# A change to a kernel

A Trainium2 kernel in raw Bass. Each change is traced through the code before it is run; then its result is given, and at the end why.

## The inputs

From the reference program:

~~~python
kernel_name = 'mk_prb_d2_jaxref_r4_d24a75'
~~~

The reference program's inputs, by name, type and shape:

~~~text
L0_attn_x: float32 [2, 2048, 256]
L0_attn_Wq: float32 [256, 256]
L0_attn_bq: float32 [256]
L0_attn_Wk: float32 [256, 256]
L0_attn_bk: float32 [256]
L0_attn_Wv: float32 [256, 256]
L0_attn_bv: float32 [256]
L0_attn_gamma: float32 [256]
L0_attn_beta: float32 [256]
L0_ffn_Wr: float32 [256, 8]
L0_ffn_br: float32 [8]
L0_ffn_W1: float32 [8, 256, 256]
L0_ffn_b1: float32 [8, 256]
L0_ffn_W2: float32 [8, 256, 256]
L0_ffn_b2: float32 [8, 256]
L1_attn_w_qkv: float32 [256, 768]
L1_attn_w_proj: float32 [256, 256]
L1_ffn_router_weight: float32 [16, 256]
L1_ffn_e_bias: float32 [16]
L1_ffn_gate_w: float32 [16, 128, 256]
L1_ffn_up_w: float32 [16, 128, 256]
L1_ffn_down_w: float32 [16, 256, 128]
L1_ffn_sh_gate_w: float32 [256, 256]
L1_ffn_sh_up_w: float32 [256, 256]
L1_ffn_sh_down_w: float32 [256, 256]
~~~

## The kernel

This version passes the check below. Parts that the changes do not touch are left out, as marked.

~~~python
from contextlib import ExitStack
import concourse.bass as bass
from concourse import mybir
P = 128
ALU = mybir.AluOpType
ACT = mybir.ActivationFunctionType
AX = mybir.AxisListType
F32 = mybir.dt.float32
BF16 = mybir.dt.bfloat16
I32 = mybir.dt.int32
U32 = mybir.dt.uint32
class Steps:
    def __init__(self, eng, sem, base=0):
        self.eng, self.sem, self.base, self.n = eng, sem, base, 0
    def __call__(self, ins):
        self.n += 1
        ins.then_inc(self.sem, 1)
        self.eng.wait_ge(self.sem, self.base + self.n)
def set_identity(nc, pool, ident, id0, id_ok):
    nc.gpsimd.memset(ident[:], 0.0).then_inc(id0, 1)
    pool.wait_ge(id0, 1)
    nc.gpsimd.affine_select(out=ident[:], in_=ident[:], compare_op=ALU.not_equal, fill=1.0, base=0,
                            pattern=[[-1, P]], channel_multiplier=1).then_inc(id_ok, 1)
class Lanes:
    def __init__(self, eng, sem, lanes, base=0):
        self.eng, self.sem, self.base, self.n = eng, sem, base, 0
        self.last = [0] * lanes
# ... lines 28 to 31 left out
        self.last[lane] = self.n
    def join(self, lane):
        if self.last[lane]:
            self.eng.wait_ge(self.sem, self.base + self.last[lane])
def staggered(eng, count, depth, stages, turn=2):
# ... lines 37 to 47 left out
def wait(eng, sem, value):
    if not (isinstance(value, int) and value <= 0):
        eng.wait_ge(sem, value)
# ... lines 51 to 70 left out
    for l, _ in each:
# ... lines 72 to 86 left out
    for l, _, _, _ in each:
# ... lines 88 to 108 left out
def norm_exact(nc, x_dram, xn_dram, mask_dram, kbias_dram, load_ahead, B, T, C, ctx):
    G = 2
    TG = T // G
    sb = lambda name, shape, dt=F32: ctx.enter_context(nc.sbuf_tensor(name, shape, dt))
    sem = lambda name: nc.alloc_semaphore(name=name)
# ... lines 114 to 117 left out
    q0 = sb("ln_q0", [P, 4, C])
# ... lines 119 to 127 left out
    SUM, NM, VAR, ROOT, REC, NSH, NSL, ZS, MASK = range(9)
# ... lines 129 to 145 left out
    with nc.Block() as block:
# ... lines 147 to 166 left out
        def _(act):
            act.wait_ge(mean_ok, 1)
            for t in range(TG):
                nc.scalar.activation(c[:, t, :], x[:, t, :], ACT.Identity, bias=st[:, NM, t:t + 1],
                                     scale=1.0).then_inc(centred, 1)
            for i, g in enumerate((1, 0)):
# ... lines 173 to 177 left out
            for t in range(T):
# ... lines 179 to 181 left out
                nc.scalar.activation(q0[:, t % 4, :], c[:, t, :], ACT.Copy,
                                     scale=st[:, REC, t:t + 1]).then_inc(quot_ok, 1)
        @block.gpsimd
        def _(pool):
# ... lines 186 to 188 left out
            for t in range(T):
                pool.wait_ge(hi_ok, t + 1)
                nc.gpsimd.tensor_tensor(lo[:, t % 4, :], q0[:, t % 4, :], hi[:, t % 4, :],
# ... lines 192 to 198 left out
        def _(dve):
# ... lines 200 to 203 left out
            for g in range(G):
# ... lines 205 to 207 left out
                ts(st[:, NM, half[g]], st[:, SUM, half[g]], -1.0 / C, None, ALU.mult).then_inc(mean_ok, 1)
            dve.wait_ge(mean_ok, G)
            for t in range(TG, T):
                ts(c[:, t, :], x[:, t, :], st[:, NM, t:t + 1], None, ALU.add).then_inc(centred_v, 1)
# ... lines 212 to 231 left out
            for t0 in range(0, T, 2):
                pair = [(i, t0 + i, (t0 + i) % 4) for i in range(2)]
                for i, t, b in pair:
                    dve.wait_ge(quot_ok, t + 1)
                    ts(hi[:, b, :].bitcast(I32), q0[:, b, :].bitcast(I32), -4096, None,
# ... lines 237 to 242 left out
                for part, root in ((lo, NSH), (hi, NSL), (lo, NSL)):
                    for i, t, b in pair:
                        lanes(i, stt, rem[:, b, :], part[:, b, :], st[:, root, t:t + 1], rem[:, b, :], ALU.mult, ALU.add)
                for i, t, b in pair:
                    lanes.join(i)
                    stt(x[:, t, :], rem[:, b, :], st[:, REC, t:t + 1], q0[:, b, :], ALU.mult,
# ... lines 249 to 254 left out
def first_weights(nc, w, C, E, ctx):
    K = C // P
    sb = lambda name, shape: ctx.enter_context(nc.sbuf_tensor(name, shape, F32))
# ... lines 258 to 262 left out
    w_in = nc.alloc_semaphore(name="b_w_in")
    def load(eng):
        eng.dma_start(wr[:], w["Wr"].rearrange("(k p) e -> p k e", p=P)).then_inc(w_in, 16)
        eng.dma_start(br[:], w["br"].unsqueeze(0)).then_inc(w_in, 16)
        for dst, name in ((wq, "Wq"), (wk, "Wk"), (wv, "Wv")):
            eng.dma_start(dst[:], w[name].rearrange("(k p) n -> p k n", p=P)).then_inc(w_in, 16)
        for dst, name in ((bq, "bq"), (bk, "bk")):
            eng.dma_start(dst[:], w[name].rearrange("(k p) -> p k", p=P),
                          allow_slow_non_contiguous=True).then_inc(w_in, 16)
        eng.dma_start(bv[:], w["bv"].unsqueeze(0).to_broadcast([P, C])).then_inc(w_in, 16)
    return (wq, wk, wv, bq, bk, bv, wr, br, w_in), load
def project_and_ffn(nc, xn_dram, w, shared, qs_dram, ks_dram, vs_dram, ffn_dram, B, T, C, HEADS, HV, ctx):
    sb = lambda name, shape, dt=F32: ctx.enter_context(nc.sbuf_tensor(name, shape, dt))
    ps = lambda name, shape, dt=F32: ctx.enter_context(nc.psum_tensor(name, shape, dt))
    sem = lambda name: nc.alloc_semaphore(name=name)
    K = C // P
    CH = 512
    TT = CH // P
    NCH = T // CH
    D = C // HEADS
    E = w["Wr"].shape[1]
    SLOTS = 2
    NQ = vs_dram.shape[0] // B
    HQ = HEADS // NQ
# ... lines 287 to 339 left out
    tiles_of = lambda u, s: bass.ds((u + s * NCH) * TT, TT)
    xn_t = xn_dram.rearrange("(n p) c -> p n c", p=P)
    ffn_t = ffn_dram.rearrange("(n p) c -> p n c", p=P)
    with nc.Block() as block:
        @block.sync
        def _(sp):
# ... lines 346 to 349 left out
            for b in range(B):
                for s in range(SLOTS):
                    e = sp.value_load(idx[0:1, b, s:s + 1], min_val=0, max_val=E - 1)
                    n = b * SLOTS + s
                    sp.dma_start(w1[:, n], w["W1"][bass.ds(e, 1)].rearrange("o (k p) n -> p (o k) n", p=P)).then_inc(exp_in, 16)
                    sp.dma_start(w2[:, n], w["W2"][bass.ds(e, 1)].rearrange("o (k p) n -> p (o k) n", p=P)).then_inc(exp_in, 16)
                    sp.dma_start(b1[:, n], w["b1"][bass.ds(e, 1)].rearrange("o (k p) -> p (o k)", p=P),
                                 allow_slow_non_contiguous=True).then_inc(exp_in, 16)
                    sp.dma_start(b2[:, n], w["b2"][bass.ds(e, 1)].to_broadcast([P, C])).then_inc(exp_in, 16)
            def store(c, u, s):
                for i in range(4):
                    sp.wait_ge(parts_ok, c * 4 + (i + 1))
                    dst = (qs_dram, ks_dram)[i // 2]
                    m = i % 2
                    hi, mid, lo = (parts[:, i % 2, p:p + 1, :] for p in range(3))
                    dst = dst[:, :, bass.ds(u * CH, CH)][s * C + m * P:s * C + m * P + P]
                    if i < 2:
                        rows = ((0, 3, parts[:, i % 2]), (3, 2, parts[:, i % 2, 0:2]), (5, 1, hi))
                    else:
                        rows = ((0, 3, hi.to_broadcast([P, 3, CH])), (3, 2, mid.to_broadcast([P, 2, CH])), (5, 1, lo))
                    for r0, nr, src in rows:
                        sp.dma_start(dst[:, r0:r0 + nr, :], src).then_inc(parts_out[i % 2], 16)
                sp.wait_ge(va_ok, c * 2 + 2)
                for q in range(NQ):
                    sp.dma_start(vs_dram[s * NQ + q][:, bass.ds(u * TT, TT)],
                                 va[:, :, q * HQ:(q + 1) * HQ, :]).then_inc(va_out, 16)
                sp.wait_ge(fo_ok, c * 2 + 2)
                sp.dma_start(ffn_t[:, tiles_of(u, s)], fo[:, s]).then_inc(fo_out[s], 16)
            staggered(sp, N, 2, [(0, store)])
            sp.wait_ge(va_out, 16 * NQ * B * NCH)
# ... lines 380 to 383 left out
        def _(pool):
            nc.gpsimd.memset(ident[:], 0.0).then_inc(ident_a, 1)
            pool.wait_ge(ident_a, 1)
            nc.gpsimd.affine_select(out=ident[:], in_=ident[:], compare_op=ALU.not_equal, fill=1.0, base=0,
                                    pattern=[[-1, P]], channel_multiplier=1).then_inc(ident_ok, 1)
# ... lines 389 to 396 left out
        def _(pe):
# ... lines 398 to 404 left out
            def turn(n, u, s):
# ... lines 406 to 457 left out
            staggered(pe, N, 2, [(1, products), (0, turn), (1, output)])
        @block.scalar
        def _(act):
# ... lines 461 to 465 left out
            def take(c, u, s):
# ... lines 467 to 481 left out
            staggered(act, N, 2, [(1, take), (0, take_turned)])
        @block.vector
        def _(dve):
# ... lines 485 to 496 left out
            def split(c, u, s):
# ... lines 498 to 506 left out
                wait(dve, va_out, c * (16 * NQ))
# ... lines 508 to 523 left out
                    dve.wait_ge(pv_ok, c * 4 + (2 + i + 1))
                    nc.vector.scalar_tensor_tensor(fo[:, s, 2 * i:2 * i + 2, :], pv[:, i], 0.5,
                                                   b2h[:, s:s + 1, :].to_broadcast([P, 2, C]), ALU.mult,
                                                   ALU.add).then_inc(fo_ok, 1)
            staggered(dve, N, 2, [(1, split), (0, take_turned), (1, output)])
def attention(nc, qs_dram, ks_dram, vs_dram, kbias_dram, mask_dram, att_dram, B, T, C, HEADS, HV, ctx):
    sb = lambda name, shape, dt=F32: ctx.enter_context(nc.sbuf_tensor(name, shape, dt))
    ps = lambda name, shape, dt=F32: ctx.enter_context(nc.psum_tensor(name, shape, dt))
    sem = lambda name: nc.alloc_semaphore(name=name)
    D = C // HEADS
    HQ = 4
    NQ = B * HEADS // HQ
    QB = 512
    NB = T // QB
    KT = T // P
    R0, R1 = 6 * D + 1, 6 * D + 4
    NEG = -2.0 ** 32
    BF16_ONES = 0x3F803F80
    W1 = 512
    NF, NS = 3, 3
    first = []
    for hh in range(HQ):
        for qt in range(KT):
            for i, k0 in enumerate(range(0, (qt + 1) * P, W1)):
                first.append((hh, qt, k0, min(W1, (qt + 1) * P - k0), i))
    groups = []
    for qb in range(NB):
        d = 4 * qb
        for kt in range(d):
            groups.append((qb, [(kt, 0, 512, 0)]))
        groups.append((qb, [(d, 0, 512, 0)]))
# ... lines 555 to 562 stand in the diff
        steps, done, spent, passed = [], 0, 0, 0
        for g in range(NG):
            for hh in range(HQ):
                steps.append(("score", g, hh))
                if with_first and FROM <= g < TO:
                    passed += width[g]
                    due = sum(cost1) * passed / (HQ * sum(width[FROM:TO]))
                    while done < N1 and spent + cost1[done] / 2 <= due:
                        steps.append(("first", done, 0))
                        spent += cost1[done]
                        done += 1
            if with_first and g == TO:
# ... lines 575 to 599 stand in the diff
    msp = sb("c_msp", [P, HQ, 3, KT], BF16)
    mT = sb("c_mT", [6 * KT, 2, P], BF16)
    maskq = sb("c_maskq", [P, NQ, KT])
    rec = sb("c_rec", [P, 4, HQ])
    att = sb("c_att", [P, NQ, KT, HQ * D])
    pf = ps("c_pf", [P, NF, W1])
    pst = ps("c_pst", [P, NS, QB])
    po = ps("c_po", [P, QB])
    pm = ps("c_pm", [P, QB])
    qk_in = [sem(f"c_qk_in{h}") for h in range(HQ)]
    v_in = [sem(f"c_v_in{i}") for i in range(2)]
    mask_in = sem("c_mask_in")
    const_p = sem("c_const_p")
    const_v = sem("c_const_v")
    score_ok = sem("c_score_ok")
    exp_ok = sem("c_exp_ok")
    values_ok = sem("c_values_ok")
    first_ok = sem("c_first_ok")
    max_ok = sem("c_max_ok")
    split_ok = sem("c_split_ok")
    mturn_ok = sem("c_mturn_ok")
    mtake_ok = sem("c_mtake_ok")
    rows_in = sem("c_rows_in")
    take_ok = sem("c_take_ok")
    turn_ok = sem("c_turn_ok")
    att_ok = sem("c_att_ok")
# ... lines 626 to 638 stand in the diff
        @block.sync
        def _(sp):
            def load(m, s):
                for hh in range(HQ):
                    h = m * HQ + hh
                    sp.dma_start(qa[0:6 * D, s, hh, :], qs_dram[bass.ds(h * (6 * D), 6 * D)]).then_inc(qk_in[hh], 16)
                    sp.dma_start(ka[0:6 * D, s, hh, :], ks_dram[bass.ds(h * (6 * D), 6 * D)]).then_inc(qk_in[hh], 16)
                    sp.dma_start(ka[6 * D:6 * D + 1, s, hh, :],
                                 kbias_dram[bass.ds(m * HQ + hh, 1)]).then_inc(qk_in[hh], 16)
                sp.dma_start(vh[:, s], vs_dram[bass.ds(m, 1)][0]).then_inc(v_in[s], 16)
            def rows(m, s):
                sp.wait_ge(mtake_ok, m + 1)
                for hh in range(HQ):
                    r = (hh % 2) * 3 * KT
                    sp.dma_start(qa[R0:R1, s, hh, :].rearrange("c (t n) -> c t n", n=P),
                                 mT[r:r + 3 * KT, hh // 2, :]).then_inc(rows_in, 16)
            for n in range(NQ):
                b = n * HQ // HEADS
                sp.dma_start(maskq[:, n], mask_dram[:, b * KT:(b + 1) * KT]).then_inc(mask_in, 16)
            sp.wait_ge(const_v, 2)
# ... lines 659 to 690 stand in the diff
            pe.wait_ge(const_p, 2)
            pe.wait_ge(const_v, 2)
            def first_step(m, s, i):
# ... lines 694 to 709 stand in the diff
                        first_step(m, sm, a)
                    elif kind == "rows":
                        pe.wait_ge(split_ok, m + 1)
                        if n is not None:
                            pe.wait_ge(att_ok, n * NB + (NB - 1))
                        for i in range(2):
                            mm = nc.tensor.transpose(pmb[0:6 * KT, i * P:(i + 1) * P],
                                                     msp[:, 2 * i:2 * i + 2].rearrange("p h c t -> p (h c t)"), idb[:])
                        mm.then_inc(mturn_ok, 1)
                    elif kind == "score":
                        if a == 0 and hh == 0:
# ... lines 721 to 752 stand in the diff
                        mm.then_inc(turn_ok, 1)
            run(None, 0, 0, 0, prologue, 0)
            quads(pe, lambda n, s, steps, turn: run(n, beside(n, steps), s, 1 - s, steps, turn))
        @block.scalar
        def _(act):
            def body(n, s, steps, turn):
                for kind, g, hh in steps:
                    if kind != "score":
                        continue
                    u = g * HQ + hh
# ... lines 763 to 770 stand in the diff
            nc.vector.memset(qa[6 * D:].rearrange("p a b t -> p (a b t)").bitcast(U32), BF16_ONES)
            nc.vector.memset(mx[:], 0.0).then_inc(const_v, 1)
            dve.wait_ge(mask_in, 16 * NQ)
            dve.wait_ge(const_v, 2)
            tt = nc.vector.tensor_tensor
            def mask_of(n):
                return maskq[:, n] if isinstance(n, int) else maskq[:, bass.ds(n, 1)][:, 0]
            def run(n, m, s, steps):
                for kind, a, hh in steps:
# ... lines 780 to 787 stand in the diff
                        step(nc.vector.tensor_reduce(nm[:], mx[:], AX.X, ALU.max))
                        step(nc.vector.tensor_scalar(nm[:], nm[:], 0.0, -1.0, ALU.max, ALU.mult))
                        step(nc.vector.tensor_copy(msp[:, :, 0, :], nm[:]))
                        step(tt(nr[:], nm[:], msp[:, :, 0, :], ALU.subtract))
                        step(nc.vector.tensor_copy(msp[:, :, 1, :], nr[:]))
# ... lines 793 to 803 stand in the diff
                        step = Steps(dve, chain2, n * (3 * NB) + 3 * a)
                        o = pm[:].rearrange("p (t h e) -> p t h e", t=4, h=HQ)
                        step(nc.vector.tensor_scalar(rec[:], o[:, :, :, D], 1e-30, None, ALU.max))
                        step(nc.vector.reciprocal(rec[:], rec[:]))
                        qm = mask_of(n)[:, a * 4:a * 4 + 4]
                        step(tt(rec[:], rec[:], over(qm, HQ), ALU.mult))
                        dst = att[:, bass.ds(n, 1)] if not isinstance(n, int) else att[:, n:n + 1]
                        dst = dst[:, 0, a * 4:a * 4 + 4, :].rearrange("p t (h d) -> p t h d", d=D)
                        tt(dst, o[:, :, :, 0:D], rec[:].unsqueeze(3).to_broadcast([P, 4, HQ, D]),
                           ALU.mult).then_inc(att_ok, 1)
            run(None, 0, 0, prologue)
            quads(dve, lambda n, s, steps, turn: run(n, beside(n, steps), s, steps))
def join_and_project(nc, x_dram, xn_dram, att_dram, ffn_dram, gamma, beta, x1_dram, wqkv, router_w, xT, QT, KT, V1,
                     QL, KL, prob, spare, B, T, C, M, ctx):
    sb = lambda name, shape, dt=F32: ctx.enter_context(nc.sbuf_tensor(name, shape, dt))
    ps = lambda name, shape, dt=F32: ctx.enter_context(nc.psum_tensor(name, shape, dt))
    sem = lambda name: nc.alloc_semaphore(name=name)
    K, TT = C // P, 4
    CH = TT * P
    NCH = T // CH
    NQ = 4
    G = sb("d_gamma", [P, C])
    Bt = sb("d_beta", [P, C])
    ident = sb("d_ident", [P, P])
    chunk_view = lambda t: t[:].rearrange("p a b -> p (a b)").rearrange("p (s t c) -> p s t c", s=2, t=TT)
    x, ff, x1, y1 = (chunk_view(t) for t in spare)
    xn = sb("d_xn", [P, 2, TT, C])
    at = sb("d_at", [P, 2, NQ, TT, C // NQ])
    o = sb("d_o", [P, 2, TT, C])
    stats = sb("d_stats", [P, 2, TT, 6])
    mv = sb("d_mv", [P, 2, 2, TT, 2])
    va, rt, rc, nq = (sb(f"d_{n}", [P, 2, 2, TT]) for n in ("va", "rt", "rc", "nq"))
    NR, E = prob.shape[1], prob.shape[2]
    NP = C // 32
# ... lines 838 to 858 left out
    turn_ok = sem("d_turn_ok")
    x1_out = [sem(f"d_x1_out{i}") for i in range(2)]
    N, DEPTH = B * NCH, 6
    place = lambda a, u, s: a.rearrange("(n p) c -> p n c", p=P)[:, bass.ds((u + s * NCH) * TT, TT), :]
    with nc.Block() as block:
        @block.sync
        def _(sp):
# ... lines 866 to 869 left out
            def load_attention(n, u, s):
                wait(sp, o_ok, n - 1)
                sp.dma_start(xn[:, s], place(xn_dram, u, s)).then_inc(in_ok[s], 16)
                for q in range(NQ):
                    sp.dma_start(at[:, s, q], att_dram[:, s * NQ + q, bass.ds(u * TT, TT), :]).then_inc(in_ok[s], 16)
# ... lines 875 to 880 left out
        def _(pool):
# ... lines 882 to 890 left out
            def keep(n, u, s):
                pool.wait_ge(xs_ok, n + 1)
                nc.gpsimd.tensor_copy(xT[:, :, bass.ds((u + s * NCH) * CH, CH)], xs[:]).then_inc(xT_ok, 1)
            staggered(pool, N, DEPTH, [(5, keep), (1, add_beta), (1, add_experts)])
        @block.scalar
        def _(act):
            def root(i):
                def body(n, u, s):
                    act.wait_ge(var_ok[i], n + 1)
                    nc.scalar.activation(rt[:, i, s], va[:, i, s], ACT.Sqrt).then_inc(root_ok[i], 1)
                return body
            def take(n, u, s):
                act.wait_ge(turn_ok, n + 1)
# ... lines 904 to 906 left out
            def take_queries(n, u, s):
                for i in range(2):
                    act.wait_ge(pq_ok, n * 4 + (i + 1))
                    nc.scalar.activation(QT[:, s * K + i, bass.ds(u * CH, CH)], pq[:, i, :], ACT.Copy,
                                         scale=0.25).then_inc(q_ok, 1)
            def take_values(n, u, s):
                for i in range(2):
                    act.wait_ge(pv_ok, n * 2 + (i + 1))
                    dst = V1[:, s, :, bass.ds(u * TT + 2 * i, 2), :].rearrange("p q t e -> p t q e")
                    nc.scalar.copy(dst, pv[:, i].rearrange("p t (q e) -> p t q e", q=NP)).then_inc(v_ok, 1)
            def store(n, u, s):
                act.wait_ge(x1_ok, n + 1)
                act.dma_start(place(x1_dram, u, s), x1[:, s]).then_inc(x1_out[s], 16)
            staggered(act, N, DEPTH, [(5, take_queries), (2, root(1)), (0, root(0)), (2, store),
                                      (5, take_values), (4, take)])
# ... lines 922 to 924 left out
            nc.scalar.activation(prob[:], pl[:], ACT.Sigmoid).then_inc(prob_ok, 1)
        @block.tensor
        def _(pe):
            pe.wait_ge(id_ok, 1)
            def turn(n, u, s):
# ... lines 930 to 934 left out
                mm.then_inc(turn_ok, 1)
            def products(n, u, s):
# ... lines 937 to 955 left out
                for t in range(TT):
                    for k in range(K):
                        mm = nc.tensor.matmul(pl[:, bass.ds((u + s * NCH) * TT + t, 1), :][:, 0], xs[:, k, t * P:(t + 1) * P],
# ... lines 959 to 961 left out
            staggered(pe, N, DEPTH, [(4, turn), (5, products)])
        @block.vector
        def _(dve):
            dve.wait_ge(w_in, 32)
            tt, ts = nc.vector.tensor_tensor, nc.vector.tensor_scalar
            def steps(i, n, per_chunk):
# ... lines 968 to 993 left out
            def attended(n, u, s):
                step = steps(0, n, 3)
                dve.wait_ge(in_ok[s], u * 80 + 80)
                wait(dve, x1_ok, n - 1)
                ins = tt(o[:, s].rearrange("p t (q e) -> p q t e", q=NQ), at[:, s],
                         xn[:, s].rearrange("p t (q e) -> p q t e", q=NQ), ALU.add)
# ... lines 1000 to 1002 left out
            def normed_attention(n, u, s):
                normalise(steps(1, n, 5), o[:, s], o[:, s], 0, s, n).then_inc(normed, 1)
                dve.wait_ge(normed, n + 1)
                tt(o[:, s], o[:, s], G[:].unsqueeze(1).to_broadcast([P, TT, C]), ALU.mult).then_inc(gm_ok, 1)
            def sum_up(n, u, s):
# ... lines 1008 to 1013 left out
                statistics(steps(2, n, 3), x1[:, s], 1, s, 1e-5)
            def second_norm(n, u, s):
                wait(dve, turn_ok, n - 1)
                normalise(steps(3, n, 5), x1[:, s], y1[:, s], 1, s, n).then_inc(y1_ok, 1)
            def take_products(n, u, s):
                for i in range(4):
                    if i < 2:
                        dve.wait_ge(q_ok, n * 2 + (i + 1))
                        src = QT[:, s * K + i, bass.ds(u * CH, CH)]
                    else:
                        dve.wait_ge(pq_ok, n * 4 + (i + 1))
                        src = pq[:, i % 2, :]
                        nc.vector.tensor_copy(KT[:, s * K + i - 2, bass.ds(u * CH, CH)], src).then_inc(k_ok, 1)
                    dst = (QL, KL)[i // 2][:, s * K + i % 2, bass.ds(u * (CH // L), CH // L)]
                    nc.vector.tensor_reduce(dst, src.rearrange("p (l n) -> p l n", n=L), AX.X,
                                            ALU.add).then_inc(ls_ok, 1)
            staggered(dve, N, DEPTH, [(1, normed_attention), (2, sum_up), (0, attended), (5, take_products), (3, second_norm)])
def landmarks(nc, QL, KL, qbd, KS, kb, KTb, Vb, VTb, T, M, D, NPR, ctx):
    sb = lambda name, shape, dt=F32: ctx.enter_context(nc.sbuf_tensor(name, shape, dt))
    ps = lambda name, shape, dt=F32: ctx.enter_context(nc.psum_tensor(name, shape, dt))
    sem = lambda name: nc.alloc_semaphore(name=name)
# ... lines 1035 to 1042 left out
    mx, sm, cm = (sb(f"l_{n}", [P, NPR]) for n in ("mx", "sm", "cm"))
# ... lines 1044 to 1051 left out
    with nc.Block() as block:
        @block.gpsimd
        def _(pool):
# ... lines 1055 to 1057 left out
            step(nc.gpsimd.affine_select(out=hm[:], in_=hm[:], compare_op=ALU.is_ge, fill=0.0, base=0,
                                         pattern=[[-D, H8]], channel_multiplier=1))
            nc.gpsimd.affine_select(out=hm[:], in_=hm[:], compare_op=ALU.is_ge, fill=0.0, base=D - 1,
                                    pattern=[[D, H8]], channel_multiplier=-1).then_inc(hm_ok, 1)
# ... lines 1062 to 1087 left out
        def _(act):
            act.wait_ge(d_ok, 1)
            nc.scalar.activation(e2[:], d2[:], ACT.Exp).then_inc(e_ok, 1)
# ... lines 1091 to 1094 left out
        def _(dve):
# ... lines 1096 to 1104 left out
            step(nc.vector.tensor_reduce(mx[:], p2[:], AX.X, ALU.max))
            tt(d2[:], p2[:], over(mx[:], M), ALU.subtract).then_inc(d_ok, 1)
            dve.wait_ge(e_ok, 1)
            step(nc.vector.tensor_reduce(sm[:], e2[:], AX.X, ALU.add))
# ... lines 1109 to 1114 left out
            step(nc.vector.tensor_reduce(cm[:], pc[:], AX.X, ALU.max))
# ... lines 1116 to 1119 left out
def kernel3(nc, qbd, KT, V1, tbd, T, M, NPR, ctx):
    sb = lambda name, shape, dt=F32: ctx.enter_context(nc.sbuf_tensor(name, shape, dt))
    ps = lambda name, shape, dt=F32: ctx.enter_context(nc.psum_tensor(name, shape, dt))
    sem = lambda name: nc.alloc_semaphore(name=name)
    NT = T // P
# ... lines 1125 to 1148 left out
    with nc.Block() as block:
        @block.gpsimd
        def _(pool):
# ... lines 1152 to 1154 left out
            for g in range(4):
                step(nc.gpsimd.affine_select(out=sel[:], in_=sel[:], compare_op=ALU.not_equal, fill=1.0,
                                             base=-32 * g, pattern=[[-1, 32]], channel_multiplier=1))
# ... lines 1158 to 1161 left out
            def operands(n, bm, r):
                wait(pool, s3_ok, n * 2 - 2)
                nc.gpsimd.tensor_copy(qst[:, r % 2], qbd[:, bass.ds(n, 1), :][:, 0]).then_inc(st_ok, 1)
                wait(pool, u_ok, n - 1)
                nc.gpsimd.tensor_copy(vst[:, r % 2], V1[:, bass.ds(n, 1)][:, 0]).then_inc(sv_ok, 1)
            staggered(pool, NPR, DEPTH, [(0, operands)], 4)
        @block.tensor
        def _(pe):
            pe.wait_ge(id_ok, 1)
            pe.wait_ge(c_ok, 1)
            def scores(n, bm, r):
                wait(pe, st_ok, n + 1)
                for i in range(4):
                    if i % 2 == 0:
                        wait(pe, ex_ok, n * 2 + (i // 2 - 1))
                    mm = nc.tensor.matmul(p3[:, i * HT // 2:(i + 1) * HT // 2], qst[:, r % 2],
                                          KT[:, bass.ds(bm, 1), i * HT // 2:(i + 1) * HT // 2][:, 0], start=True, stop=True)
                    if i % 2 == 1:
                        mm.then_inc(s3_ok, 1)
            def turn(n, bm, r):
# ... lines 1182 to 1189 left out
            def values(n, bm, r):
# ... lines 1191 to 1202 left out
            staggered(pe, NPR, DEPTH, [(1, scores), (3, gather), (2, turn), (2, values)], 4)
        @block.scalar
        def _(act):
# ... lines 1206 to 1210 left out
            def exp(n, bm, r):
# ... lines 1212 to 1214 left out
                for h in range(2):
                    cols = slice(h * HT, (h + 1) * HT)
                    nc.scalar.activation(e3[:, s, cols], p3[:, cols], ACT.Exp, bias=nmx[:, s:s + 1],
# ... lines 1218 to 1249 left out
def inverse(nc, KTb, Vb, VTb, tbd, W, e_bias, comb, comb_dram, GR, TOPG, TOPK, SCALE, NPR, ITERS, ctx):
    sb = lambda name, shape, dt=F32: ctx.enter_context(nc.sbuf_tensor(name, shape, dt))
    ps = lambda name, shape, dt=F32: ctx.enter_context(nc.psum_tensor(name, shape, dt))
    sem = lambda name: nc.alloc_semaphore(name=name)
    NG = NPR // 4
    At, X = (sb(f"i_{n}", [P, NPR, P]) for n in ("At", "X"))
# ... lines 1256 to 1259 left out
    EG = E // GR
# ... lines 1261 to 1272 left out
    with nc.Block() as block:
# ... lines 1274 to 1288 left out
        def _(pe):
            with pe.Fori(0, ITERS) as it:
                plan = ((KTb, Vb), (Vb, KTb), (At, X), (At, X), (VTb, B3), (B3, VTb))
                for i, (lhs, rhs) in enumerate(plan):
                    for g in range(NG):
                        dv = {0: 0, 1: 0, 2: 1, 3: 2, 4: 3, 5: 3}[i]
                        ac = {0: 0, 1: 0, 2: 1, 3: 1, 4: 1, 5: 1}[i]
                        if dv == 0:
                            pe.wait_ge(dv_ok, it * (3 * NG))
                            pe.wait_ge(ac_ok, it * (3 * NG))
                        else:
                            pe.wait_ge(dv_ok, it * (3 * NG) + ((dv - 1) * NG + g + 1))
                            pe.wait_ge(ac_ok, it * (3 * NG) + ((ac - 1) * NG + g + 1))
                        if i == 5:
                            pe.wait_ge(dv_ok, it * (3 * NG) + (2 * NG + g + 1))
# ... lines 1304 to 1308 left out
            pe.wait_ge(ac_ok, ITERS * 3 * NG)
            pe.wait_ge(dv_ok, ITERS * 3 * NG)
# ... lines 1311 to 1320 left out
        def _(act):
            with act.Fori(0, ITERS) as it:
                for i, dst, scale in ((1, At, 1.0), (4, Vb, 0.25), (5, VTb, 0.25)):
                    for g in range(NG):
                        act.wait_ge(mm_ok, it * (6 * NG) + (i * NG + g + 1))
# ... lines 1326 to 1329 left out
            act.wait_ge(ac_ok, ITERS * 3 * NG + 1)
        @block.vector
        def _(dve):
# ... lines 1333 to 1335 left out
            groups = sc[:].rearrange("p t (g i) -> p t g i", i=EG)
# ... lines 1337 to 1355 left out
            def count(val, n, items):
                for i0 in items:
                    for after in (True, False):
                        part = []
# ... lines 1360 to 1386 left out
            def polynomial(it, i, dst, e):
                for g in range(NG):
                    dve.wait_ge(mm_ok, it * (6 * NG) + (i * NG + g + 1))
# ... lines 1390 to 1392 left out
            for it in range(ITERS):
                for j, (i, dst, e) in enumerate(((0, X, 0), (2, X, 1), (3, B3, 2))):
                    polynomial(it, i, dst, e)
                    part = it * 3 + j
# ... lines 1397 to 1407 left out
def kernel1(nc, QT, KS, W, wproj, x1_dram, x2_dram, load_ahead, B, T, C, M, D, ctx):
    sb = lambda name, shape, dt=F32: ctx.enter_context(nc.sbuf_tensor(name, shape, dt))
    ps = lambda name, shape, dt=F32: ctx.enter_context(nc.psum_tensor(name, shape, dt))
    sem = lambda name: nc.alloc_semaphore(name=name)
# ... lines 1412 to 1414 left out
    NT = T // P
# ... lines 1416 to 1425 left out
    mx, sm, rs = (sb(f"k_{n}", [P, 2, H]) for n in ("mx", "sm", "rs"))
# ... lines 1427 to 1433 left out
    id0, id_ok, hm_ok, w_in, kbd_ok, chain_p, max_ok, sum_ok = (
        sem(f"k_{n}") for n in ("id0", "id_ok", "hm_ok", "w_in", "kbd_ok", "chain_p", "max_ok", "sum_ok"))
# ... lines 1436 to 1439 left out
    at = lambda a, n, u, s: a.rearrange("(n p) c -> n p c", p=P)[bass.ds(u + s * NT, 1)][0]
    with nc.Block() as block:
        @block.sync
        def _(sp):
            sp.dma_start(wp[:], wproj.rearrange("(k p) n -> p k n", p=P)).then_inc(w_in, 16)
            load_ahead(sp)
            def load(n, u, s):
                wait(sp, x2_ok, n - 1)
                sp.dma_start(x1[:, s], at(x1_dram, n, u, s)).then_inc(x_in[s], 16)
            def store(n, u, s):
                wait(sp, x2_ok, n + 1)
                sp.dma_start(at(x2_dram, n, u, s), x2[:, s]).then_inc(x_out[s], 16)
# ... lines 1452 to 1455 left out
        def _(pool):
# ... lines 1457 to 1459 left out
            step(nc.gpsimd.affine_select(out=hm[:], in_=hm[:], compare_op=ALU.is_ge, fill=0.0, base=0,
                                         pattern=[[-D, H8]], channel_multiplier=1))
            nc.gpsimd.affine_select(out=hm[:], in_=hm[:], compare_op=ALU.is_ge, fill=0.0, base=D - 1,
                                    pattern=[[D, H8]], channel_multiplier=-1).then_inc(hm_ok, 1)
            def queries(n, u, s):
                wait(pool, s_ok, n - 1)
                nc.gpsimd.tensor_copy(qst[:, s], QT[:, s * K:s * K + K, bass.ds(u * P, P)]).then_inc(q_ok, 1)
# ... lines 1467 to 1472 left out
        def _(pe):
# ... lines 1474 to 1483 left out
            def turn(n, u, s):
# ... lines 1485 to 1489 left out
            def values(n, u, s):
# ... lines 1491 to 1505 left out
        def _(act):
# ... lines 1507 to 1510 left out
            def exp(n, u, s):
                wait(act, d_ok, n + 1)
                wait(act, n_ok, n - 1)
                nc.scalar.activation(e[:, s], d[:, s], ACT.Exp).then_inc(e_ok, 1)
# ... lines 1515 to 1520 left out
        def _(dve):
# ... lines 1522 to 1525 left out
            def shift(n, u, s):
                wait(dve, s_ok, n + 1)
                nc.vector.tensor_reduce(mx[:, s], p1[:, s], AX.X, ALU.max).then_inc(max_ok, 1)
                wait(dve, max_ok, n + 1)
                wait(dve, e_ok, n - 1)
                nc.vector.tensor_tensor(d[:, s], p1[:, s], over(mx[:, s], M), ALU.subtract).then_inc(d_ok, 1)
            def sums(n, u, s):
                wait(dve, e_ok, n + 1)
                nc.vector.tensor_reduce(sm[:, s], e[:, s], AX.X, ALU.add).then_inc(sum_ok, 1)
# ... lines 1535 to 1543 left out
def expert_weights(nc, gw, uw, dw, sgw, suw, sdw, C, I, E, NSH, ctx):
    sb = lambda name, shape: ctx.enter_context(nc.sbuf_tensor(name, shape, F32))
    g, u = (sb(n, [P, C // P, E + NSH, I]) for n in ("x_g", "x_u"))
    d = sb("x_d", [P, E + NSH, C])
    w_in = nc.alloc_semaphore(name="x_w_in")
    def load(eng):
        for e0, n, gs, us, ds in ((0, E, gw, uw, dw), (E, NSH, sgw, suw, sdw)):
            eng.dma_start(g[:, :, e0:e0 + n, :], gs.rearrange("(k p) e i -> p k e i", p=P)).then_inc(w_in, 16)
            eng.dma_start(u[:, :, e0:e0 + n, :], us.rearrange("(k p) e i -> p k e i", p=P)).then_inc(w_in, 16)
            eng.dma_start(d[:, e0:e0 + n, :], ds).then_inc(w_in, 16)
    return g, u, d, w_in, load
def experts(nc, xT, g, u, d, w_in, comb_dram, x2_dram, out_dram, N, C, E, NSH, ctx):
    sb = lambda name, shape, dt=F32: ctx.enter_context(nc.sbuf_tensor(name, shape, dt))
    ps = lambda name, shape, dt=F32: ctx.enter_context(nc.psum_tensor(name, shape, dt))
    sem = lambda name: nc.alloc_semaphore(name=name)
    K, CH, TT = C // P, 512, 4
# ... lines 1560 to 1567 left out
    py = ps("x_py", [P, 2, TT, C])
# ... lines 1569 to 1576 left out
    with nc.Block() as block:
        @block.sync
        def _(sp):
            def body(s, c, t):
                sp.wait_ge(o_ok, c * 2)
                sp.dma_start(cb[:, s], comb_dram[:, bass.ds(c * CH, CH)].unsqueeze(0).to_broadcast([P, E, CH])).then_inc(cb_in[s], 16)
                sp.dma_start(x2[:, s], tiled(x2_dram)[:, bass.ds(c * TT, TT), :]).then_inc(cb_in[s], 16)
            chunks(sp, body)
        @block.gpsimd
        def _(pool):
            def body(s, c, t):
                pool.wait_ge(cb_in[s], t * 32 + 32)
                for e in range(E):
                    pool.wait_ge(s_ok, c * EA + (e + 1))
                    nc.gpsimd.tensor_tensor(sg[:, e % 2], sg[:, e % 2], cb[:, s, e], ALU.mult).then_inc(m_ok, 1)
            chunks(pool, body)
        @block.tensor
        def _(pe):
            pe.wait_ge(w_in, 96)
            def body(s, c, t):
                for e in range(EA + 1):
                    if e < EA:
                        pe.wait_ge(h_ok, c * EA + max(e - 1, 0))
                        for i, w in enumerate((g, u)):
                            for k in range(K):
                                mm = nc.tensor.matmul(pg[:, e % 2, i, :], w[:, k, e, :], xT[:, k, bass.ds(c * CH, CH)],
                                                      start=(k == 0), stop=(k == K - 1))
                            mm.then_inc((g_ok, u_ok)[i], 1)
                    if e >= 1:
                        if e == 1:
                            pe.wait_ge(o_ok, c * 2)
                        pe.wait_ge(h_ok, c * EA + e)
                        for q in range(TT):
                            mm = nc.tensor.matmul(py[:, s, q, :], h[:, (e - 1) % 2, q * P:(q + 1) * P], d[:, e - 1, :],
                                                  start=(e == 1 and q % 2 == 0), stop=(e == EA and q % 2 == 1),
                                                  skip_group_check=True)
                        mm.then_inc(y_ok, 1)
            chunks(pe, body)
        @block.scalar
        def _(act):
            def body(s, c, t):
                for e in range(EA):
                    act.wait_ge(g_ok, c * EA + (e + 1))
                    if e >= 2:
                        act.wait_ge(h_ok, c * EA + (e - 1))
                    else:
                        act.wait_ge(h_ok, c * EA)
                    nc.scalar.activation(sg[:, e % 2], pg[:, e % 2, 0, :], ACT.Silu).then_inc(s_ok, 1)
                act.wait_ge(o_ok, c * 2 + 4)
                act.dma_start(tiled(out_dram)[:, bass.ds(c * TT, TT), :], o[:]).then_inc(out_ok, 16)
# ... lines 1627 to 1629 left out
        def _(dve):
            dve.sem_inc(o_ok, 2)
            def body(s, c, t):
                for e in range(EA):
                    routed = e < E
                    if routed:
                        dve.wait_ge(m_ok, c * E + (e + 1))
                    else:
                        dve.wait_ge(s_ok, c * EA + (e + 1))
                    dve.wait_ge(u_ok, c * EA + (e + 1))
                    dve.wait_ge(y_ok, c * EA + max(e - 1, 0))
                    nc.vector.tensor_tensor(h[:, e % 2], pg[:, e % 2, 1, :], sg[:, e % 2],
                                            ALU.mult).then_inc(h_ok, 1)
                dve.wait_ge(y_ok, c * EA + EA)
                dve.wait_ge(cb_in[s], t * 32 + 32)
                dve.wait_ge(out_ok, c * 16)
                for i in range(2):
                    nc.vector.tensor_tensor(o[:, 2 * i:2 * i + 2], py[:, s, 2 * i:2 * i + 2], x2[:, s, 2 * i:2 * i + 2],
                                            ALU.add).then_inc(o_ok, 1)
            chunks(dve, body)
def two_layers(nc, x, Wq, bq, Wk, bk, Wv, bv, gamma, beta, Wr, br, W1, b1, W2, b2, w_qkv, w_proj, router_wT, e_bias,
               gate_w, up_w, down_w, sh_gate_w, sh_up_w, sh_down_w, out):
    B, T, C = x.shape
    N = B * T
    HEADS, HV = 16, 32
    DA = C // HEADS
    NQ = B * HEADS // 4
    NPR = B * HEADS // 2
# ... lines 1658 to 1660 left out
    NSH = sh_gate_w.shape[1]
    flat = lambda a: a.rearrange("b t c -> (b t) c")
    dram = lambda name, shape, dt=F32: nc.dram_tensor(name, shape, dt).ap()
# ... lines 1664 to 1670 left out
    att = dram("s_att", [P, NQ, T // P, 4 * DA])
# ... lines 1672 to 1685 left out
    with nc.cleanup_on_exit():
        with ExitStack() as layer:
            xT = layer.enter_context(nc.sbuf_tensor("xT", [P, C // P, N], F32))
            with ExitStack() as lm:
# ... lines 1690 to 1693 left out
                with ExitStack() as k23:
# ... lines 1695 to 1698 left out
                    with ExitStack() as kv:
                        s3 = lambda name, shape: kv.enter_context(nc.sbuf_tensor(name, shape, F32))
                        KT = s3("KT", [P, B * C // P, T])
# ... lines 1702 to 1724 left out
def kernel(**inputs):
# ... lines 1726 to 1740 left out
    for name in _INS:
        v = _np.ascontiguousarray(a[name])
        arrays[f"in_{name}_dram"] = v
        args.append(nc.dram_tensor(f"in_{name}_dram", v.shape, _mybir.dt.from_np(v.dtype), kind="ExternalInput").ap())
    shape = a['L0_attn_x'].shape
    args.append(nc.dram_tensor("out_0_dram", shape, _mybir.dt.float32, kind="ExternalOutput").ap())
# ... lines 1747 to 1749 left out
~~~

## The check

Each version is built for the chip and then run in the instruction-level simulator with its race detector on. The run must end, and the outputs must be finite and agree with the reference within bounds. A version can fail by a data race, a semaphore race, a deadlock, NaN or inf, wrong values, a read of memory that it has not written, or a refusal by the build. The simulator fills memory that was never written with NaN and refuses most reads of bytes that still belong to an earlier tile.

## Change 1, to the kernel above

~~~diff
--- before.py
+++ after.py
@@ -555,8 +555,13 @@
         groups.append((qb, [(d + 1, 128, 384, 0), (d + 3, 384, 128, 384)]))
         groups.append((qb, [(d + 2, 256, 256, 0)]))
     NG, N1 = len(groups), len(first)
+    ends = [i for i, f in enumerate(first) if f[2] + f[3] == (f[1] + 1) * P]
     last = [max(g for g in range(NG) if groups[g][0] == qb) for qb in range(NB)]
+    LAG, NP = 2, 3
+    assert NG % NP == 0
     FROM, TO = 2, NG - 3
+    corners = [(g, at) for g in range(NG) for kt, q0, qn, at in groups[g][1] if kt >= 4 * groups[g][0]]
+    NM = len(corners)
     cost1 = [f[3] + 64 for f in first]
     width = [sum(p[2] for p in g[1]) + 64 for g in groups]
     def plan(with_first):
@@ -575,25 +580,25 @@
                 steps.append(("max", 0, 0))
             if with_first and g == TO + 1:
                 steps.append(("rows", 0, 0))
-            if g >= 1:
-                steps.append(("values", g - 1, 0))
-                if g - 1 in last:
-                    steps.append(("take", last.index(g - 1), 0))
-            if g >= 2 and g - 2 in last:
-                steps.append(("turn", last.index(g - 2), 0))
+            if g >= LAG:
+                steps.append(("values", g - LAG, 0))
+                if g - LAG in last:
+                    steps.append(("take", last.index(g - LAG), 0))
+            if g >= LAG + 1 and g - LAG - 1 in last:
+                steps.append(("turn", last.index(g - LAG - 1), 0))
         assert done == (N1 if with_first else 0)
-        steps += [("values", NG - 1, 0), ("take", NB - 1, 0), ("turn", NB - 1, 0)]
+        steps += [("values", g, 0) for g in range(NG - LAG, NG)] + [("take", NB - 1, 0), ("turn", NB - 1, 0)]
         return steps
     prologue = [("first", i, 0) for i in range(N1)] + [("max", 0, 0), ("rows", 0, 0)]
     qa = sb("c_qa", [P, 2, HQ, T], BF16)
     ka = sb("c_ka", [P, 2, HQ, T], BF16)
     vh = sb("c_vh", [P, 2, KT, HQ, HV])
-    prob = sb("c_prob", [P, 2, HQ, QB])
+    prob = sb("c_prob", [P, NP, HQ, QB])
     osb = sb("c_osb", [P, QB])
     idf = sb("c_idf", [P, P])
     idb = sb("c_idb", [P, P], BF16)
-    negq = sb("c_negq", [P, P], BF16)
-    negk = sb("c_negk", [P, P], BF16)
+    cut = sb("c_cut", [P, W1])
+    spare = sb("c_spare", [P, 2, W1])
     mx = sb("c_mx", [P, HQ, KT, T // W1])
     nm = sb("c_nm", [P, HQ, KT])
     nr = sb("c_nr", [P, HQ, KT])
@@ -626,13 +631,12 @@
     chain = sem("c_chain")
     chain2 = sem("c_chain2")
     att_out = sem("c_att_out")
+    corner_ok = sem("c_corner_ok")
+    spare_ok = sem("c_spare_ok")
     pmb = pm[:].bitcast(BF16)
     def quads(eng, body):
-        with eng.Fori(0, NQ // 2 - 1) as j:
-            for s in range(2):
-                body(j * 2 + s, s, plan(True), j)
-        body(NQ - 2, 0, plan(True), NQ // 2 - 1)
-        body(NQ - 1, 1, plan(False), NQ // 2 - 1)
+        for n in range(NQ):
+            body(n, n % 2, plan(n < NQ - 1), n // 2)
     def beside(n, steps):
         return n + 1 if ("max", 0, 0) in steps else n
     with nc.Block() as block:
@@ -659,32 +663,37 @@
             load(0, 0)
             rows(0, 0)
             def body(n, s, steps):
-                sp.wait_ge(values_ok, n * NG)
+                if n:
+                    sp.wait_ge(values_ok, n * NG)
                 load(n + 1, 1 - s)
                 rows(n + 1, 1 - s)
-            with sp.Fori(0, NQ // 2 - 1) as j:
-                for s in range(2):
-                    body(j * 2 + s, s, plan(True))
-            body(NQ - 2, 0, plan(True))
+            for n in range(NQ - 1):
+                body(n, n % 2, plan(True))
         @block.gpsimd
         def _(pool):
             nc.gpsimd.memset(idf[:], 0.0)
             nc.gpsimd.memset(idb[:], 0.0)
-            nc.gpsimd.memset(negq[:], 0.0)
-            nc.gpsimd.memset(negk[:], 0.0).then_inc(const_p, 1)
+            nc.gpsimd.memset(cut[:], 0.0).then_inc(const_p, 1)
             pool.wait_ge(const_p, 1)
             for t in (idf, idb):
                 nc.gpsimd.affine_select(out=t[:], in_=t[:], compare_op=ALU.not_equal, fill=1.0, base=0,
                                         pattern=[[-1, P]], channel_multiplier=1)
-            nc.gpsimd.affine_select(out=negq[:], in_=negq[:], compare_op=ALU.is_ge, fill=NEG, base=0,
-                                    pattern=[[-1, P]], channel_multiplier=1)
-            nc.gpsimd.affine_select(out=negk[:], in_=negk[:], compare_op=ALU.is_ge, fill=NEG, base=0,
-                                    pattern=[[1, P]], channel_multiplier=-1).then_inc(const_p, 1)
+            nc.gpsimd.affine_select(out=cut[:, W1 - P:], in_=cut[:, W1 - P:], compare_op=ALU.is_ge, fill=NEG, base=0,
+                                    pattern=[[-1, P]], channel_multiplier=1).then_inc(const_p, 1)
             pool.wait_ge(const_p, 2)
             nc.gpsimd.memset(ka[6 * D:].rearrange("p a b t -> p (a b t)").bitcast(U32), BF16_ONES).then_inc(const_v, 1)
-            with pool.Fori(0, NQ) as n:
+            def store(n):
                 pool.wait_ge(att_ok, n * NB + NB)
-                pool.dma_start(att_dram[:, bass.ds(n, 1)], att[:, bass.ds(n, 1)]).then_inc(att_out, 16)
+                pool.dma_start(att_dram[:, n:n + 1], att[:, n:n + 1]).then_inc(att_out, 16)
+            for n in range(NQ):
+                for i, (g, at) in enumerate(corners):
+                    pool.wait_ge(exp_ok, n * (NG * HQ) + (g + 1) * HQ)
+                    tri = prob[:, g % NP, :, at:at + P]
+                    nc.gpsimd.affine_select(out=tri, in_=tri, compare_op=ALU.is_ge, fill=0.0, base=0,
+                                            pattern=[[0, HQ], [1, P]], channel_multiplier=-1).then_inc(corner_ok, 1)
+                    if i == 4 and n:
+                        store(n - 1)
+            store(NQ - 1)
             pool.wait_ge(att_out, 16 * NQ)
         @block.tensor
         def _(pe):
@@ -694,16 +703,9 @@
                 hh, qt, k0, kn, _ = first[i]
                 if qt == 0:
                     pe.wait_ge(qk_in[hh], m * 48 + 48)
-                pe.wait_ge(max_ok, m * N1 + max(i - (NF - 1), 0))
-                diag = k0 + kn == (qt + 1) * P
-                for c in range(0, kn, 512):
-                    w = min(512, kn - c)
-                    mine = diag and c + w == kn
-                    mm = nc.tensor.matmul(pf[:, i % NF, c:c + w], qa[0:R0, s, hh, qt * P:(qt + 1) * P],
-                                          ka[0:R0, s, hh, k0 + c:k0 + c + w], start=True, stop=not mine)
-                if diag:
-                    mm = nc.tensor.matmul(pf[:, i % NF, kn - P:kn], idb[:], negq[:], start=False, stop=True)
-                mm.then_inc(first_ok, 1)
+                wait(pe, max_ok, m * N1 + max(i - (NF - 1), 0))
+                nc.tensor.matmul(pf[:, i % NF, 0:kn], qa[0:R0, s, hh, qt * P:(qt + 1) * P], ka[0:R0, s, hh, k0:k0 + kn],
+                                 start=True, stop=True).then_inc(first_ok, 1)
             def run(n, m, s, sm, steps, turn):
                 for kind, a, hh in steps:
                     if kind == "first":
@@ -721,32 +723,32 @@
                             pe.wait_ge(rows_in, n * 64 + 64)
                         qb, pieces = groups[a]
                         u = a * HQ + hh
-                        pe.wait_ge(exp_ok, n * (NG * HQ) + max(u - (NS - 1), 0))
+                        wait(pe, exp_ok, n * (NG * HQ) + max(u - (NS - 1), 0))
                         for kt, q0, qn, at in pieces:
-                            diag = kt >= 4 * qb
                             mm = nc.tensor.matmul(pst[:, u % NS, at:at + qn], ka[0:R1, s, hh, kt * P:(kt + 1) * P],
                                                   qa[0:R1, s, hh, qb * QB + q0:qb * QB + q0 + qn],
-                                                  start=True, stop=not diag)
-                            if diag:
-                                mm = nc.tensor.matmul(pst[:, u % NS, at:at + P], idb[:], negk[:], start=False, stop=True)
+                                                  start=True, stop=True)
                         mm.then_inc(score_ok, 1)
                     elif kind == "values":
                         qb, pieces = groups[a]
                         if a == 0:
                             pe.wait_ge(v_in[s], turn * 16 + 16)
                         if a == 0 or groups[a - 1][0] != qb:
-                            pe.wait_ge(take_ok, n * NB + qb)
+                            wait(pe, take_ok, n * NB + qb)
                         pe.wait_ge(exp_ok, n * (NG * HQ) + (a + 1) * HQ)
+                        cut_here = [i for i, (g, _) in enumerate(corners) if g == a]
+                        if cut_here:
+                            pe.wait_ge(corner_ok, n * NM + cut_here[-1] + 1)
                         for kt, q0, qn, at in pieces:
                             for h in range(HQ):
                                 mm = nc.tensor.matmul(po[HV * h:HV * h + HV, q0:q0 + qn], vh[:, s, kt, h, :],
-                                                      prob[:, a % 2, h, at:at + qn], start=(kt == 0),
+                                                      prob[:, a % NP, h, at:at + qn], start=(kt == 0),
                                                       stop=(a in last and kt == pieces[-1][0]),
                                                       tile_position=(0, HV * h))
                         mm.then_inc(values_ok, 1)
                     elif kind == "turn":
                         pe.wait_ge(take_ok, n * NB + (a + 1))
-                        pe.wait_ge(att_ok, n * NB + a)
+                        wait(pe, att_ok, n * NB + a)
                         pe.wait_ge(mtake_ok, (m if a == NB - 1 else n) + 1)
                         for t in range(4):
                             mm = nc.tensor.transpose(pm[:, t * P:(t + 1) * P], osb[:, t * P:(t + 1) * P], idf[:])
@@ -763,8 +765,8 @@
                     w = sum(p[2] for p in groups[g][1])
                     act.wait_ge(score_ok, n * (NG * HQ) + (u + 1))
                     if hh == 0:
-                        act.wait_ge(values_ok, n * NG + max(g - 1, 0))
-                    nc.scalar.activation(prob[:, g % 2, hh, 0:w], pst[:, u % NS, 0:w], ACT.Exp).then_inc(exp_ok, 1)
+                        wait(act, values_ok, n * NG + g - (NP - 1))
+                    nc.scalar.activation(prob[:, g % NP, hh, 0:w], pst[:, u % NS, 0:w], ACT.Exp).then_inc(exp_ok, 1)
             quads(act, body)
         @block.vector
         def _(dve):
@@ -780,8 +782,15 @@
                     if kind == "first":
                         fh, qt, k0, kn, part = first[a]
                         dve.wait_ge(first_ok, m * N1 + (a + 1))
-                        nc.vector.tensor_reduce(mx[:, fh, qt, part:part + 1], pf[:, a % NF, 0:kn], AX.X,
-                                                ALU.max).then_inc(max_ok, 1)
+                        if k0 + kn == (qt + 1) * P:
+                            j = ends.index(a)
+                            if j >= 2:
+                                dve.wait_ge(max_ok, m * N1 + ends[j - 2] + 1)
+                            nc.vector.tensor_tensor_reduce(spare[:, j % 2, 0:kn], pf[:, a % NF, 0:kn], cut[:, W1 - kn:], 1.0, 0.0,
+                                                           ALU.add, ALU.max, mx[:, fh, qt, part:part + 1]).then_inc(max_ok, 1)
+                        else:
+                            nc.vector.tensor_reduce(mx[:, fh, qt, part:part + 1], pf[:, a % NF, 0:kn], AX.X,
+                                                    ALU.max).then_inc(max_ok, 1)
                     elif kind == "max":
                         dve.wait_ge(max_ok, m * N1 + N1)
                         step = Steps(dve, chain, m * 5)
@@ -793,11 +802,11 @@
                         tt(msp[:, :, 2, :], nr[:], msp[:, :, 1, :], ALU.subtract).then_inc(split_ok, 1)
                     elif kind == "rows":
                         dve.wait_ge(mturn_ok, m + 1)
-                        dve.wait_ge(rows_in, m * 64)
+                        wait(dve, rows_in, m * 64)
                         nc.vector.tensor_copy(mT[:], pmb[0:6 * KT, 0:2 * P].rearrange("p (i n) -> p i n", i=2)).then_inc(mtake_ok, 1)
                     elif kind == "take":
                         dve.wait_ge(values_ok, n * NG + (last[a] + 1))
-                        dve.wait_ge(turn_ok, n * NB + a)
+                        wait(dve, turn_ok, n * NB + a)
                         nc.vector.tensor_copy(osb[:], po[:]).then_inc(take_ok, 1)
                     elif kind == "turn":
                         dve.wait_ge(turn_ok, n * NB + (a + 1))
~~~

### Trace

1. Hunks in order.
   - `ends`, `LAG`, `NP`, `assert NG % NP == 0`, `corners`, `NM`: new constants.
   - `plan`: values, take and turn come one group later.
   - `prob` grows from two to three slots. `negq` and `negk` go; `cut` [P,512] and `spare` [P,2,512] arrive in fp32.
   - Semaphores `corner_ok` and `spare_ok` are added.
   - `quads` and the sync loop are unrolled in Python.
   - The gpsimd queue builds `cut`, zeroes triangles of `prob`, and stores `att`.
   - PE: the mask matmuls go from `pf` and `pst`, and values waits on `corner_ok`.
   - ScalarE: slot `g % NP`, waiting for `g - (NP - 1)`.
   - VectorE: end pieces use `tensor_tensor_reduce` with `cut`. Several waits become `wait(...)`.

2. Shapes. Is the assertion met? Each query block gives 4·qb + 3 groups. NB = 2 would give 10 and fail; NB = 4 gives 3+7+11+15 = 36, divisible by 3. T itself reaches `attention` through a call in lines not printed. `mT` has 6·KT partitions, so KT is at most 21, and T = 2048 fits with 96. In the join, `s * NQ + q` with NQ = 4 and s < 2 gives eight quads. The trace continues with NB = 4, NG = 36, NQ = 8, D = 16, N1 = 4·40 = 160. The assertion rests on that T.

3. The plan. For g = 2 it gives values 0, g = 4 values 2 and take 0, g = 5 turn 0, g = 11 take 1, g = 12 turn 1. The loop ends at g = 35 with values 33. The tail adds values 34, 35, take 3, turn 3. Each group appears once, and 34 is not in `last`, so no take is lost. Take 2 comes at g = 22 and turn 2 at g = 23.

4. Slots of `prob`. Group g reuses the slot of g-3. Exp waits `values_ok` ≥ n·36 + g - 2, which counts values g-3 as finished. At n = 0, g = 3 the wait is 1, so values 0 is done. At n = 1, g = 0 it is 34, so values 33 of the previous quad is done, and 33 % 3 = 0 is the right slot. For g = 1 the wait is 35 and covers group 34. For g = 0..2 of quad 0 the value is ≤ 0 and the helper skips it, over fresh memory. The quad boundary holds because 36 divides by 3.

5. Can PE and ScalarE block each other? PE issues scores g after values g-3, which stand in step g-1. Exp g needs only values g-3. Scores need `exp_ok` u-2, which is earlier work. For the first three groups no values wait is issued. No cycle appears.

6. The gpsimd masking. The read waits `exp_ok` ≥ n·144 + (g+1)·4, so all four heads are written. The increment is `corner_ok`. PE waits `n * NM + cut_here[-1] + 1`: corners are group 0 → 1, group 1 → indices 1 and 2 → 3, group 2 → 4, group 7 (block 1) → 5, and so on up to 16. For the two-piece group the later index is used. ScalarE's rewrite of the slot waits on values, and values on `corner_ok`, so the in-place select is ordered on both sides. Neighbouring selects within a query block touch other slots or other columns (0 and 384 in group d+1). Each works within its own partition, so the warning about different Q7 cores does not apply.

7. Is the triangle the right one? Partition is key, free index is query; `[1, P]` with multiplier -1 keeps q - k ≥ 0, as the removed `negk` did. Piece d+i starts at query 128·i, so its first 128 columns at `at` are the diagonal block in every piece. The pattern has dims HQ and P, matching the [P,4,128] view.

8. Exp now runs on unmasked future keys. Could it overflow? The shift covers causal keys only, clamped at 0 or more, so the exponent could be positive. Inf would need an excess near 88 over the row's maximum, from layer-normed activations with D = 16. The select then fills 0 rather than multiplying. The data bound is not printed, so a small risk remains.

9. Does the store on gpsimd block masking? After corner 4 of quad n it waits `att_ok` ≥ n·4. The last turn of quad n-1 precedes quad n's work on PE and VectorE, and its corners are finished. No cycle. The last store and the final wait of 128 on `att_out` match eight stores.

10. `cut`. The memset increments `const_p`; the select on its last 128 columns gives the second increment. Who orders VectorE's first read? VectorE waits `const_v` ≥ 2, one of whose increments is the gpsimd memset of `ka`, issued after `pool.wait_ge(const_p, 2)`. That closes it. `cut[:, W1 - kn:]` has kn columns with the triangle last: kn = 128 takes only the triangle, kn = 512 everything. It keeps p - i ≥ 0 with queries on partitions, as `negq` did.

11. `tensor_tensor_reduce`. One input is PSUM and one SBUF, with one PSUM tensor as the PSUM page allows; output and [P,1] accumulator are in SBUF, all from partition 0. The Trainium skill does not give its argument order. Read as scale 1.0, seed 0.0, add, max, the result is max(0, score + cut). The later `ALU.max` with 0.0 already clamps, so the seed changes nothing.

12. `spare` reuse: for j ≥ 2 the wait is for `ends[j - 2] + 1`. At j = 2, `ends` is 0, 1, 2, so `max_ok` ≥ 1. At a quad's start, j = 0 follows the "max" step, which waited for all 160. `pf` slot i % 3 waits i-2 completions, so i = 3 waits 1. Every branch increments `max_ok` once.

13. PSUM. Group d+1 writes columns 0..383 and then 384..511 with `start=True` each. The second clears bits, not data, and nothing accumulates afterwards. `po` flags are unchanged, and each new block waits for take. `pf` now uses one matmul of at most 512 columns, one bank.

14. `pm`. "rows" at g = 34 waits `att_ok` n·4 + 3, which turn 2 supplies from step 23. Turn 3 waits `mtake_ok` m + 1. With the last plan m = n, so 8 is reached. The added lag does not cross these.

15. Unrolled loads. For n = 0 the wait was 0 before. Load 1 follows rows 0, which follows `mtake_ok` 1, after PE saw all 48 on each `qk_in`. Load n+1 waits for all values of n-1, whose scores precede them on PE. `v_in` is per slot and its `turn` is n // 2: n = 7 waits 64.

16. Space. Growth is about 13.5 KiB; the printed attention buffers sum to roughly 148 KiB, and even another 32 KiB fits 208. What else is live is not printed. `spare_ok` is never used, harmless.

17. Forecast: no fault was found. The riskiest access is the gpsimd rewrite of `prob` between exp and values, closed by `pe.wait_ge(corner_ok, n * NM + cut_here[-1] + 1)` and ScalarE's `values_ok` wait. What remains is T behind the assertion, the new instruction's signature, and the size of unmasked scores. A pass is expected.

Verdict before the run: it passes the check (chance of passing: 82 in 100).

### Result

The version produced NaN or inf.

~~~text
NonfiniteError: dt.float32@c_pst_set:[[1536, 128], [1, 512]]_acted has 1 nonfinite elements, 0.00152587890625%
~~~

## Trying a fix

Step 8's overflow happened: `c_pst_set` is `pst`, and 1 of 128·512 elements, the printed 0.00152587890625%, became nonfinite in ScalarE's Exp, before the select could zero it. A finite cap can precede Exp; on VectorE it leaves PE unmasked, and GpSimd cannot reach PSUM.

~~~diff
--- before.py
+++ after.py
@@ -563,4 +563,7 @@
     corners = [(g, at) for g in range(NG) for kt, q0, qn, at in groups[g][1] if kt >= 4 * groups[g][0]]
     NM = len(corners)
+    capped = sorted({g for g, _ in corners})
+    NCAP = len(capped) * HQ
+    CAP = 64.0
     cost1 = [f[3] + 64 for f in first]
     width = [sum(p[2] for p in g[1]) + 64 for g in groups]
@@ -765,4 +768,6 @@
                     w = sum(p[2] for p in groups[g][1])
                     act.wait_ge(score_ok, n * (NG * HQ) + (u + 1))
+                    if g in capped:
+                        act.wait_ge(spare_ok, n * NCAP + capped.index(g) * HQ + hh + 1)
                     if hh == 0:
                         wait(act, values_ok, n * NG + g - (NP - 1))
@@ -792,4 +797,11 @@
                             nc.vector.tensor_reduce(mx[:, fh, qt, part:part + 1], pf[:, a % NF, 0:kn], AX.X,
                                                     ALU.max).then_inc(max_ok, 1)
+                    elif kind == "score":
+                        if a in capped:
+                            u = a * HQ + hh
+                            w = sum(p[2] for p in groups[a][1])
+                            dve.wait_ge(score_ok, n * (NG * HQ) + (u + 1))
+                            nc.vector.tensor_scalar(pst[:, u % NS, 0:w], pst[:, u % NS, 0:w], CAP, None,
+                                                    ALU.min).then_inc(spare_ok, 1)
                     elif kind == "max":
                         dve.wait_ge(max_ok, m * N1 + N1)
~~~

Exp of at most 64 is finite, and causal scores, already shifted to about zero or below, pass the cap unchanged; the select still zeroes the future keys. VectorE caps in plan order and each wait points at earlier plan work, so no cycle appears. With NB = 4 the count is 12 groups by four heads, 48 per quad. The risks are the in-place PSUM write and a fault in masking or shift that the overflow hid. Chance of passing: 85 in 100.

The patched version passed the check.

The run ends with finite outputs that agree with the reference, so the patch cures the fault: Exp's input is bounded, and the select still sets the result. It does not show which element had overflowed, and the patched version was not run on a chip. PE stays free of mask matmuls. Given up is some overlap: Exp in `capped` groups waits for VectorE, which caps the causal columns too. No other Exp needs it.

## Why change 1 failed

Exp stays finite only where its shifted input stays below about 88. A row shift that covers every score it reads ensures that, and so does a cap. Here `mx` takes its end pieces with `cut`, so the shift covers causal keys only, while the diagonal blocks hand future keys to Exp as well. Before the change the `negk` matmul put -2.0 ** 32 on those keys first, which made their Exp 0.

The Trainium skill's ScalarE page says that exp overflows far positive, so a chip would likely produce inf there too. Whether the output suffers is unclear: the select writes 0.0 over every such corner before values reads it, but how it treats an inf input is not shown.

The trace in hindsight. Step 8 reached the place and closed it wrongly. It said "Inf would need an excess near 88 over the row's maximum, from layer-normed activations with D = 16", then called the risk small. Layer norm bounds the activations, but the scores also pass through `Wq`, `Wk` and their biases, and no printed line bounds those.

Step 8 also leaned on the select filling 0. Here the check fails on the inf in Exp's own result, so a later overwrite does not help. Early rows are most exposed, since query 0 has a single causal key for its maximum.

The recounted schedule numbers hold for NB = 4: 36 groups, 16 corners, 160 first pieces, 13.5 KiB of growth. Step 11's doubt about the `tensor_tensor_reduce` signature is met by the patched version, which keeps that call and passes. Step 16's unused `spare_ok` now counts the caps. The runs showed no second fault.

To carry over. When a causal mask moves from before Exp to after it while the row shift still covers only the kept keys, look for a line that bounds the masked scores. Without a bound on those scores less the shift, inf at Exp is an open risk that depends on the data, and a check that rejects nonfinite values on the way will report it.
